# Two-layer graph kernel: separate staging for the feature columns, a second set of adjacency slots in layer 1 over retired memory, more PSUM banks for the first projection, and new slot and load counting

A Trainium2 kernel in raw Bass, reviewed for correctness before it was run.

## The reference

~~~python
import numpy as np
import jax
import jax.numpy as jnp
def _softmax(x, axis=-1):
    return jax.nn.softmax(x, axis=axis)
def _gelu(x):
    return jax.nn.gelu(x, approximate=True)
def _silu(x):
    return jax.nn.silu(x)
def _sigmoid(x):
    return jax.nn.sigmoid(x)
def _layernorm(x, axis=-1, eps=1e-05):
    m = jnp.mean(x, axis=axis, keepdims=True)
    v = jnp.var(x, axis=axis, keepdims=True)
    return (x - m) / jnp.sqrt(v + eps)
def _scatter_add(tgt, idx, src, axis=0):
    return tgt.at[idx].add(src)
def _segment_sum(src, seg, n):
    return jax.ops.segment_sum(src, seg, n)
kernel_name = 'mk_adj_resnorm_d2_adj_r2_64f22c'
def setup_inputs(seed: int=0):
    np.random.seed(seed)
    _w = jnp.asarray
    def _rec_inputs():
        import jax
        import jax.numpy as jnp
        _gk = jax.random.key(seed)
        x = -0.0005207 + 1.001 * jax.random.normal(jax.random.fold_in(_gk, 1), (8192, 128), jnp.float32)
        _a = jax.random.bernoulli(jax.random.fold_in(_gk, 2), 0.000488281, (8192, 8192))
        _a = jnp.logical_or(_a, jnp.swapaxes(_a, -1, -2))
        _a = jnp.logical_or(_a, jnp.eye(8192, dtype=bool))
        _af = _a.astype(jnp.float32)
        _af = _af * jax.random.uniform(jax.random.fold_in(_gk, 3), (8192, 8192), jnp.float32, 0.05, 1)
        adj = _af
        return (x, adj)
    x, adj = _rec_inputs()
    def _L0_gnn_setup():
        import jax, jax.numpy as jnp
        import numpy as np
        N, F, OUT = (4096, 128, 128)
        key = jax.random.key(seed)
        k1, k2, k3, k4 = jax.random.split(key, 4)
        features = jax.random.normal(k1, (N, F), dtype=jnp.float32)
        adj = jax.random.uniform(k2, (N, N), dtype=jnp.float32)
        gain = float(np.sqrt(2.0))
        b_n = gain * np.sqrt(6.0 / (F + F))
        neigh_W = jax.random.uniform(k3, (F, F), dtype=jnp.float32, minval=-b_n, maxval=b_n)
        b_l = gain * np.sqrt(6.0 / (2 * F + OUT))
        lin_W = jax.random.uniform(k4, (OUT, 2 * F), dtype=jnp.float32, minval=-b_l, maxval=b_l)
        return {'features': features, 'adj': adj, 'neigh_W': neigh_W, 'lin_W': lin_W}
    _L0_gnn_all = _L0_gnn_setup()
    _L0_gnn_in = {k: v for k, v in _L0_gnn_all.items() if k in ('neigh_W', 'lin_W')}
    del _L0_gnn_all
    def _L1_gnn_setup():
        import jax, jax.numpy as jnp
        import numpy as np
        N_NODES = 8192
        D_FEAT = 128
        key = jax.random.key(seed)
        k1, k2, k3, k4 = jax.random.split(key, 4)
        X = jax.random.normal(k1, (N_NODES, D_FEAT), dtype=jnp.float32)
        A_hat = jax.random.uniform(k2, (N_NODES, N_NODES), dtype=jnp.float32) / N_NODES
        w = jax.random.uniform(k3, (N_NODES,), dtype=jnp.float32)
        W_agg = jax.random.normal(k4, (D_FEAT, D_FEAT), dtype=jnp.float32) / np.sqrt(D_FEAT)
        return {'X': X, 'A_hat': A_hat, 'w': w, 'W_agg': W_agg}
    _L1_gnn_all = _L1_gnn_setup()
    _L1_gnn_in = {k: v for k, v in _L1_gnn_all.items() if k in ('w', 'W_agg')}
    del _L1_gnn_all
    return {'x': x, 'adj': adj, 'L0_gnn_neigh_W': _L0_gnn_in['neigh_W'], 'L0_gnn_lin_W': _L0_gnn_in['lin_W'], 'L1_gnn_w': _L1_gnn_in['w'], 'L1_gnn_W_agg': _L1_gnn_in['W_agg']}
def reference(x, adj, L0_gnn_neigh_W, L0_gnn_lin_W, L1_gnn_w, L1_gnn_W_agg):
    import jax
    import jax.numpy as jnp
    def _L0_gnn_ref(features, adj, neigh_W, lin_W):
        import jax, jax.numpy as jnp
        import numpy as np
        N, F, OUT = (4096, 128, 128)
        h = features @ neigh_W.T
        deg = adj.sum(axis=1, keepdims=True) + 1.0
        h = adj @ h / deg
        z = jnp.concatenate([features, h], axis=-1) @ lin_W.T
        return z
    def _L1_gnn_ref(X, A_hat, w, W_agg):
        import jax, jax.numpy as jnp
        import numpy as np
        N_NODES = 8192
        D_FEAT = 128
        agg = jnp.matmul(jnp.matmul(A_hat, X), W_agg)
        agg = jax.nn.relu(agg)
        s = jax.nn.sigmoid(w)[:, None]
        return s * agg + (1.0 - s) * X
    x = _layernorm(x + _L0_gnn_ref(x, adj, L0_gnn_neigh_W, L0_gnn_lin_W), axis=-1)
    x = _layernorm(x + _L1_gnn_ref(x, adj, L1_gnn_w, L1_gnn_W_agg), axis=-1)
    return x
_drawn_inputs = setup_inputs
def setup_inputs(seed=0):
    import zlib
    import numpy as np
    out = dict(_drawn_inputs(seed))
    spreads = {}
    factors = {}
    for name, (base, spread) in spreads.items():
        noise = np.random.default_rng([zlib.crc32(name.encode()), seed]).standard_normal(out[name].shape)
        drawn = base * np.exp(spread * noise) if base else spread * noise
        out[name] = jnp.asarray(drawn.astype(out[name].dtype))
    for name, factor in factors.items():
        out[name] = (out[name] * factor).astype(out[name].dtype)
    return out
~~~

## The kernel before

This version passed the check below.

~~~python
from contextlib import ExitStack
import concourse.bass as bass
from concourse import mybir
ALU = mybir.AluOpType
ACT = mybir.ActivationFunctionType
F32 = mybir.dt.float32
F32R = mybir.dt.float32r
P = 128
NODES = 8192
FEAT = 128
LAST = FEAT - 1
BLOCK = 512
CHUNKS = NODES // P
BLOCKS = NODES // BLOCK
SUBS = BLOCK // P
TILE_CHUNKS = SUBS
TILES = CHUNKS // TILE_CHUNKS
TILE_COLS = TILE_CHUNKS * BLOCK
RING = 4
PIECE_CHUNKS = 2
PIECE_COLS = PIECE_CHUNKS * BLOCK
TILE_PIECES = TILE_CHUNKS // PIECE_CHUNKS
HI_BUFS = 4
LO_BUFS = 2
QUARTERS = NODES // TILE_COLS
BANK_CHUNKS = 2
H_FILLS = CHUNKS // BANK_CHUNKS
QUARTER_FILLS = H_FILLS // QUARTERS
H_BANKS = 3
EPS = 1e-5
MOST_SHARED = 8
GROUPS = [(b, b + 1, b) for b in range(MOST_SHARED)] + [(MOST_SHARED, BLOCKS, MOST_SHARED)]
FIRST_SHARING = 1
LOOP_FIRST = MOST_SHARED
ACT_STEPS = {4: "copy sums", 6: "copy partial", 8: "part", 14: "std", 18: "x1 hi"}
PE_TURN = 1
DVE_STEPS = {1: "add partial", 2: "residual", 3: "inverse", 4: "y", 5: "moments", 7: "normalise", 9: "x1 lo"}
PARTIAL_LOAD = 6
def graph_two_layers(nc, adj_tiles, xT, neigh_W, lin_WT, w_nodes, W_agg, partials, out):
    with ExitStack() as ctx:
        def sb(name, shape, dt=F32):
            return ctx.enter_context(nc.sbuf_tensor(name, shape, dt))
        def bank(name):
            return ctx.enter_context(nc.psum_tensor(name, [P, BLOCK], F32))
        def sem(name):
            return ctx.enter_context(nc.semaphore(name))
        ring = sb("ring", [P, RING, TILE_COLS])
        adj_hi = sb("adj_hi", [P, HI_BUFS, PIECE_COLS], F32R)
        adj_lo = sb("adj_lo", [P, LO_BUFS, TILE_COLS], F32R)
        h_hi = sb("h_hi", [P, CHUNKS, FEAT], F32R)
        h_lo = sb("h_lo", [P, CHUNKS, FEAT], F32R)
        x1_hi = sb("x1_hi", [P, CHUNKS, FEAT], F32R)
        x1_lo = sb("x1_lo", [P, CHUNKS, FEAT], F32R)
        neigh_w = sb("neigh_w", [P, FEAT])
        lin_w = sb("lin_w", [P, 2, FEAT])
        agg_w = sb("agg_w", [P, FEAT])
        w_sb = sb("w_sb", [P, CHUNKS])
        ident = sb("ident", [P, FEAT])
        g_raw = sb("g_raw", [P, FEAT])
        first_w = sb("first_w", [P, 2, FEAT])
        gate = sb("gate", [P, CHUNKS])
        keep = sb("keep", [P, CHUNKS])
        sumT = sb("sumT", [P, BLOCK])
        partial_out = sb("partial_out", [P, BLOCK])
        partial_in = sb("partial_in", [P, BLOCK])
        part = sb("part", [P, SUBS, FEAT])
        y = sb("y", [P, SUBS, FEAT])
        eps = sb("eps", [P, 1])
        inv_deg = sb("inv_deg", [P, SUBS])
        deg1 = sb("deg1", [P, SUBS])
        stats = sb("stats", [P, SUBS, 6])
        moments = sb("moments", [P, SUBS, 2])
        std = sb("std", [P, SUBS])
        rstd = sb("rstd", [P, SUBS])
        acc = [bank("acc0"), bank("acc1")]
        acc_partial = bank("acc_partial")
        turned = bank("turned")
        h_ps = [bank(f"h_ps{n}") for n in range(H_BANKS)]
        turned_v = turned[:, :].rearrange("p (s f) -> p s f", s=SUBS)
        weights_in = sem("weights_in")
        late_in = sem("late_in")
        quarter_in = [sem(f"quarter_in{q}") for q in range(QUARTERS)]
        tile_in = [sem(f"tile_in{r}") for r in range(RING)]
        partial_stored = sem("partial_stored")
        partial_loaded = sem("partial_loaded")
        out_done = sem("out_done")
        ident_zero = sem("ident_zero")
        ident_made = sem("ident_made")
        ones_made = sem("ones_made")
        eps_made = sem("eps_made")
        g_summed = sem("g_summed")
        g_copied = sem("g_copied")
        g_shifted = sem("g_shifted")
        self_made = sem("self_made")
        gate_made = sem("gate_made")
        keep_made = sem("keep_made")
        h_summed = sem("h_summed")
        h_hi_made = sem("h_hi_made")
        h_lo_made = sem("h_lo_made")
        hi_made = sem("hi_made")
        lo_made = sem("lo_made")
        hi_used = sem("hi_used")
        tile_used = sem("tile_used")
        sum_copied = sem("sum_copied")
        sum_added = sem("sum_added")
        partial_copied = sem("partial_copied")
        turned_made = sem("turned_made")
        part_made = sem("part_made")
        deg_made = sem("deg_made")
        inv_made = sem("inv_made")
        residual_made = sem("residual_made")
        y_made = sem("y_made")
        stats_made = sem("stats_made")
        moments_made = sem("moments_made")
        std_made = sem("std_made")
        rstd_made = sem("rstd_made")
        normed_made = sem("normed_made")
        x1_hi_made = sem("x1_hi_made")
        x1_lo_made = sem("x1_lo_made")
        def all_blocks(engine, step):
            for layer in range(2):
                for first, end, shared in GROUPS:
                    if first < LOOP_FIRST:
                        for b in range(first, end):
                            step(layer, b, shared, b % 2)
                    else:
                        with engine.Fori(0, (end - first) // 2) as pair:
                            step(layer, pair * 2 + first, shared, 0)
                            step(layer, pair * 2 + (first + 1), shared, 1)
        def before(layer, b):
            if isinstance(b, int) and b == 0:
                return None if layer == 0 else (0, BLOCKS - 1)
            return layer, b - 1
        def number(layer, b):
            return b + layer * BLOCKS if layer else b
        def shares(b):
            return not isinstance(b, int) or b >= FIRST_SHARING
        def tile_order(layer, shared):
            return list(range(shared, TILES)) + (list(range(shared)) if layer == 0 else [])
        def tiles_before(layer, b, shared, per=1):
            if layer == 0:
                return b * (TILES // per)
            done = BLOCKS * TILES
            for first, end, s in GROUPS:
                if s == shared:
                    break
                done += (end - first) * (TILES - s)
            return b * ((TILES - shared) // per) + (done - first * (TILES - shared)) // per
        def buffer_of(layer, b, shared, n, count, per=1):
            done = tiles_before(layer, b, shared) if isinstance(b, int) else 0
            return (done * per + n) % count
        def slot_loads(layer, b, shared, t):
            if isinstance(b, int):
                return (tiles_before(layer, b, shared) + t) // RING + 1
            return tiles_before(layer, b, shared, RING) + (t // RING + 1)
        block = ctx.enter_context(nc.Block())
        @block.sync
        def _(sp):
            sp.dma_start(neigh_w[:, :], neigh_W).then_inc(weights_in, 16)
            sp.dma_start(lin_w[:, :, :], lin_WT).then_inc(weights_in, 16)
            for q in range(QUARTERS):
                sp.dma_start(ring[:, q, :], xT[:, q * TILE_COLS:(q + 1) * TILE_COLS]).then_inc(quarter_in[q], 16)
            sp.dma_start(agg_w[:, :], W_agg).then_inc(late_in, 16)
            sp.dma_start(w_sb[:, :], w_nodes).then_inc(late_in, 16)
            def load_block(layer, b, shared, parity):
                if layer == 1 and isinstance(b, int) and b == FIRST_SHARING:
                    sp.wait_ge(partial_stored, 16 * (BLOCKS - FIRST_SHARING))
                for t, tile in enumerate(tile_order(layer, shared)):
                    if before(layer, b) is None and t < RING:
                        sp.wait_ge(h_summed, (t + 1) * QUARTER_FILLS)
                    else:
                        sp.wait_ge(lo_made, tiles_before(layer, b, shared) + (t - RING + 1))
                    slot = buffer_of(layer, b, shared, t, RING)
                    sp.dma_start(ring[:, slot, :], adj_tiles[b * TILES + tile, :, :]).then_inc(tile_in[slot], 16)
                    if layer == 1 and shares(b) and t == PARTIAL_LOAD:
                        sp.wait_ge(sum_added, b)
                        sp.dma_start(partial_in[:, :], partials[b - FIRST_SHARING, :, :]).then_inc(partial_loaded, 16)
            all_blocks(sp, load_block)
        @block.gpsimd
        def _(pool):
            nc.gpsimd.memset(ident[:, :], 0.0).then_inc(ident_zero, 1)
            nc.gpsimd.memset(eps[:, :], EPS).then_inc(eps_made, 1)
            nc.gpsimd.memset(h_hi[:, :, LAST:FEAT].bitcast(F32), 1.0)
            nc.gpsimd.memset(h_lo[:, :, LAST:FEAT].bitcast(F32), 0.0).then_inc(ones_made, 1)
            pool.wait_ge(ident_zero, 1)
            nc.gpsimd.affine_select(out=ident[:, :], in_=ident[:, :], compare_op=ALU.not_equal, fill=1.0, base=0,
                                    pattern=[[-1, FEAT]], channel_multiplier=1).then_inc(ident_made, 1)
            with pool.Fori(0, BLOCKS - FIRST_SHARING) as n:
                pool.wait_ge(partial_copied, n + 1)
                pool.dma_start(partials[n, :, :], partial_out[:, :]).then_inc(partial_stored, 16)
            pool.wait_ge(partial_stored, 16 * (BLOCKS - FIRST_SHARING))
            with pool.Fori(0, BLOCKS) as b:
                pool.wait_ge(normed_made, b + (BLOCKS + 1))
                pool.dma_start(out[:, bass.ds(b * SUBS, SUBS), :], y[:, :, :]).then_inc(out_done, 16)
            pool.wait_ge(out_done, 16 * BLOCKS)
        @block.scalar
        def _(act):
            act.wait_ge(g_summed, 1)
            nc.scalar.copy(g_raw[:, :], turned[:, 0:FEAT]).then_inc(g_copied, 1)
            for c in range(H_FILLS):
                act.wait_ge(h_summed, c + 1)
                src = h_ps[c % H_BANKS][:, :].rearrange("p (c w f) -> p c w f", c=BANK_CHUNKS, w=2)
                chunks = slice(c * BANK_CHUNKS, (c + 1) * BANK_CHUNKS)
                nc.scalar.copy(h_hi[:, chunks, 0:LAST], src[:, :, 0, 0:LAST])
                nc.scalar.copy(x1_hi[:, chunks, :], src[:, :, 1, :]).then_inc(h_hi_made, 1)
            act.wait_ge(late_in, 32)
            nc.scalar.activation(gate[:, :], w_sb[:, :], ACT.Sigmoid).then_inc(gate_made, 1)
            act.wait_ge(eps_made, 1)
            def finish(layer, b, step, tiles_done):
                n = number(layer, b)
                if step == "copy sums" and layer == 0:
                    act.wait_ge(tile_used, tiles_done)
                    if not (isinstance(b, int) and b == 0):
                        act.wait_ge(turned_made, n)
                    nc.scalar.copy(sumT[:, :], acc_of(b)[:, :]).then_inc(sum_copied, 1)
                elif step == "copy partial" and layer == 0 and shares(b):
                    if not (isinstance(b, int) and b == FIRST_SHARING):
                        act.wait_ge(partial_stored, (b - FIRST_SHARING) * 16)
                    nc.scalar.copy(partial_out[:, :], acc_partial[:, :]).then_inc(partial_copied, 1)
                elif step == "part" and layer == 1:
                    act.wait_ge(turned_made, n + 1)
                    for s in range(SUBS):
                        done = nc.scalar.activation(part[:, s, :], turned_v[:, s, :], ACT.Relu,
                                                    scale=gate[:, bass.ds(b * SUBS + s, 1)])
                    done.then_inc(part_made, 1)
                elif step == "std":
                    act.wait_ge(moments_made, n + 1)
                    nc.scalar.activation(std[:, :], moments[:, :, 1], ACT.Sqrt, bias=eps[:, :]).then_inc(std_made, 1)
                elif step == "x1 hi" and layer == 0:
                    act.wait_ge(normed_made, n + 1)
                    nc.scalar.copy(x1_hi[:, bass.ds(b * SUBS, SUBS), :], y[:, :, :]).then_inc(x1_hi_made, 1)
            parity_now = [0]
            def acc_of(b):
                return acc[1 - parity_now[0]]
            def round_block(layer, b, shared, parity):
                parity_now[0] = parity
                tiles_done = tiles_before(layer, b, shared)
                for j in range(len(tile_order(layer, shared)) * TILE_PIECES):
                    t, half = j // TILE_PIECES, j % TILE_PIECES
                    slot = buffer_of(layer, b, shared, t, RING)
                    if half == 0:
                        act.wait_ge(tile_in[slot], slot_loads(layer, b, shared, t) * 16)
                    if before(layer, b) is not None or j >= HI_BUFS:
                        act.wait_ge(hi_used, tiles_done * TILE_PIECES + (j - HI_BUFS + 1))
                        if half == 0:
                            act.wait_ge(lo_made, tiles_done + (t - HI_BUFS // TILE_PIECES + 1))
                    nc.scalar.copy(adj_hi[:, buffer_of(layer, b, shared, j, HI_BUFS, TILE_PIECES), :],
                                   ring[:, slot, half * PIECE_COLS:(half + 1) * PIECE_COLS]).then_inc(hi_made, 1)
                    if before(layer, b) is not None and j in ACT_STEPS:
                        finish(*before(layer, b), ACT_STEPS[j], tiles_done)
            all_blocks(act, round_block)
            for step in ACT_STEPS.values():
                finish(1, BLOCKS - 1, step, None)
        @block.vector
        def _(dve):
            dve.wait_ge(g_copied, 1)
            nc.vector.tensor_scalar(first_w[:, 0, :], g_raw[:, :], g_raw[:, LAST:FEAT], None, ALU.subtract).then_inc(g_shifted, 1)
            dve.wait_ge(ident_made, 1)
            dve.wait_ge(weights_in, 32)
            nc.vector.tensor_tensor(first_w[:, 1, :], lin_w[:, 0, :], ident[:, :], ALU.add).then_inc(self_made, 1)
            for c in range(H_FILLS):
                dve.wait_ge(h_hi_made, c + 1)
                src = h_ps[c % H_BANKS][:, :].rearrange("p (c w f) -> p c w f", c=BANK_CHUNKS, w=2)
                chunks = slice(c * BANK_CHUNKS, (c + 1) * BANK_CHUNKS)
                nc.vector.tensor_tensor(h_lo[:, chunks, 0:LAST], src[:, :, 0, 0:LAST],
                                        h_hi[:, chunks, 0:LAST].bitcast(F32), ALU.subtract)
                nc.vector.tensor_tensor(x1_lo[:, chunks, :], src[:, :, 1, :],
                                        x1_hi[:, chunks, :].bitcast(F32), ALU.subtract).then_inc(h_lo_made, 1)
            dve.wait_ge(gate_made, 1)
            nc.vector.tensor_scalar(keep[:, :], gate[:, :], -1.0, 2.0, ALU.mult, ALU.add).then_inc(keep_made, 1)
            dve.wait_ge(keep_made, 1)
            def finish(layer, b, parity, step, tiles_done):
                n = number(layer, b)
                nodes = bass.ds(b * SUBS, SUBS)
                if step == "add partial" and layer == 1:
                    dve.wait_ge(tile_used, tiles_done)
                    dve.wait_ge(turned_made, n)
                    if shares(b):
                        dve.wait_ge(partial_loaded, (b - FIRST_SHARING + 1) * 16)
                        nc.vector.tensor_tensor(sumT[:, :], acc[parity][:, :], partial_in[:, :], ALU.add).then_inc(sum_added, 1)
                    else:
                        nc.vector.tensor_copy(sumT[:, :], acc[parity][:, :]).then_inc(sum_added, 1)
                elif step == "residual":
                    if layer == 0 and isinstance(b, int) and b == 0:
                        dve.wait_ge(h_lo_made, H_FILLS)
                    if layer == 1 and isinstance(b, int) and b == 0:
                        dve.wait_ge(x1_lo_made, BLOCKS)
                    elif layer == 1:
                        dve.wait_ge(out_done, b * 16)
                    nc.vector.tensor_tensor(y[:, :, :], x1_hi[:, nodes, :].bitcast(F32),
                                            x1_lo[:, nodes, :].bitcast(F32), ALU.add).then_inc(residual_made, 1)
                elif step == "inverse" and layer == 0:
                    dve.wait_ge(turned_made, n + 1)
                    nc.vector.tensor_scalar(deg1[:, :], turned_v[:, :, LAST], 1.0, None, ALU.add).then_inc(deg_made, 1)
                    dve.wait_ge(deg_made, b + 1)
                    nc.vector.reciprocal(inv_deg[:, :], deg1[:, :]).then_inc(inv_made, 1)
                elif step == "y":
                    dve.wait_ge(residual_made, n + 1)
                    if layer == 0:
                        dve.wait_ge(inv_made, b + 1)
                        for s in range(SUBS):
                            done = nc.vector.scalar_tensor_tensor(out=y[:, s, 0:LAST], in0=turned_v[:, s, 0:LAST],
                                                                  scalar=inv_deg[:, s:s + 1], in1=y[:, s, 0:LAST],
                                                                  op0=ALU.mult, op1=ALU.add)
                    else:
                        dve.wait_ge(part_made, b + 1)
                        for s in range(SUBS):
                            done = nc.vector.scalar_tensor_tensor(out=y[:, s, :], in0=y[:, s, :],
                                                                  scalar=keep[:, bass.ds(b * SUBS + s, 1)],
                                                                  in1=part[:, s, :], op0=ALU.mult, op1=ALU.add)
                    done.then_inc(y_made, 1)
                    dve.wait_ge(y_made, n + 1)
                    for s in range(SUBS):
                        done = nc.vector.bn_stats(stats[:, s, :], y[:, s, :])
                    done.then_inc(stats_made, 1)
                elif step == "moments":
                    for s in range(SUBS):
                        done = nc.vector.bn_aggr(moments[:, s, :], stats[:, s, :])
                    done.then_inc(moments_made, 1)
                elif step == "normalise":
                    dve.wait_ge(std_made, n + 1)
                    nc.vector.reciprocal(rstd[:, :], std[:, :]).then_inc(rstd_made, 1)
                    dve.wait_ge(rstd_made, n + 1)
                    for s in range(SUBS):
                        done = nc.vector.tensor_scalar(y[:, s, :], y[:, s, :], moments[:, s, 0:1],
                                                       rstd[:, s:s + 1], ALU.subtract, ALU.mult)
                    done.then_inc(normed_made, 1)
                elif step == "x1 lo" and layer == 0:
                    dve.wait_ge(x1_hi_made, b + 1)
                    nc.vector.tensor_tensor(x1_lo[:, nodes, :], y[:, :, :],
                                            x1_hi[:, nodes, :].bitcast(F32), ALU.subtract).then_inc(x1_lo_made, 1)
            def split_block(layer, b, shared, parity):
                tiles_done = tiles_before(layer, b, shared)
                for t in range(len(tile_order(layer, shared))):
                    hi_at = buffer_of(layer, b, shared, t * TILE_PIECES, HI_BUFS, TILE_PIECES)
                    step = DVE_STEPS.get(t) if before(layer, b) is not None else None
                    dve.wait_ge(hi_made, (tiles_done + (t + 1)) * TILE_PIECES)
                    if before(layer, b) is not None or t >= LO_BUFS:
                        dve.wait_ge(tile_used, tiles_done + (t - LO_BUFS + 1))
                    if step == "moments":
                        dve.wait_ge(stats_made, number(layer, b))
                    nc.vector.tensor_tensor(adj_lo[:, buffer_of(layer, b, shared, t, LO_BUFS), :],
                                            ring[:, buffer_of(layer, b, shared, t, RING), :],
                                            adj_hi[:, hi_at:hi_at + TILE_PIECES, :].bitcast(F32).rearrange("p a n -> p (a n)"),
                                            ALU.subtract).then_inc(lo_made, 1)
                    if step is not None:
                        finish(*before(layer, b), 1 - parity, step, tiles_done)
            all_blocks(dve, split_block)
            for step in DVE_STEPS.values():
                if step == "moments":
                    dve.wait_ge(stats_made, 2 * BLOCKS)
                finish(1, BLOCKS - 1, 1, step, ALL_TILES)
        @block.tensor
        def _(pe):
            pe.wait_ge(weights_in, 32)
            nc.tensor.matmul(turned[:, 0:FEAT], neigh_w[:, :], lin_w[:, 1, :], start=True, stop=True).then_inc(g_summed, 1)
            pe.wait_ge(g_shifted, 1)
            pe.wait_ge(self_made, 1)
            for c in range(H_FILLS):
                if c % QUARTER_FILLS == 0:
                    pe.wait_ge(quarter_in[c // QUARTER_FILLS], 16)
                if c >= H_BANKS:
                    pe.wait_ge(h_lo_made, c - H_BANKS + 1)
                for s in range(BANK_CHUNKS):
                    at = (c % QUARTER_FILLS) * BANK_CHUNKS * P + s * P
                    done = nc.tensor.matmul(h_ps[c % H_BANKS][:, s * 2 * FEAT:(s + 1) * 2 * FEAT],
                                            ring[:, c // QUARTER_FILLS, at:at + P],
                                            first_w[:, :, :].rearrange("p w f -> p (w f)"), start=True, stop=True)
                done.then_inc(h_summed, 1)
            pe.wait_ge(ones_made, 1)
            def finish(layer, b):
                n = number(layer, b)
                if layer == 0:
                    pe.wait_ge(sum_copied, b + 1)
                else:
                    pe.wait_ge(sum_added, b + 1)
                if isinstance(b, int) and b == 0 and layer == 1:
                    pe.wait_ge(late_in, 32)
                if not (isinstance(b, int) and b == 0 and layer == 0):
                    pe.wait_ge(y_made, n)
                for s in range(SUBS):
                    if layer == 0:
                        done = nc.tensor.transpose(turned_v[:, s, :], sumT[:, s * P:(s + 1) * P], ident[:, :])
                    else:
                        done = nc.tensor.matmul(turned_v[:, s, :], sumT[:, s * P:(s + 1) * P], agg_w[:, :],
                                                start=True, stop=True)
                done.then_inc(turned_made, 1)
            def sum_block(layer, b, shared, parity):
                tiles_done = tiles_before(layer, b, shared)
                order = tile_order(layer, shared)
                if not isinstance(b, int) or b >= 2:
                    pe.wait_ge(sum_added if layer else sum_copied, b - 1)
                elif layer == 1:
                    pe.wait_ge(sum_copied, BLOCKS - 1 + b)
                for t, tile in enumerate(order):
                    feats = [(acc[parity], *((x1_hi, x1_lo) if layer else (h_hi, h_lo)), t == 0, t == len(order) - 1)]
                    if layer == 0 and tile < shared:
                        feats.append((acc_partial, x1_hi, x1_lo, tile == 0, tile == shared - 1))
                        if tile == 0 or tile == shared - 1:
                            pe.wait_ge(x1_lo_made, shared if tile == shared - 1 else shared - 1)
                        if tile == 0:
                            if not (isinstance(b, int) and b == FIRST_SHARING):
                                pe.wait_ge(partial_copied, b - FIRST_SHARING)
                    if layer == 1 and isinstance(b, int) and b == 0 and tile in (0, TILES - 1):
                        pe.wait_ge(x1_lo_made, BLOCKS - 1 if tile == 0 else BLOCKS)
                    for half in range(TILE_PIECES):
                        j = t * TILE_PIECES + half
                        hi_buf = buffer_of(layer, b, shared, j, HI_BUFS, TILE_PIECES)
                        chunk = tile * TILE_CHUNKS + half * PIECE_CHUNKS
                        if before(layer, b) is None:
                            pe.wait_ge(h_lo_made, (chunk + PIECE_CHUNKS) // BANK_CHUNKS)
                        pe.wait_ge(hi_made, tiles_done * TILE_PIECES + (j + 1))
                        for bank_, feat_hi, feat_lo, first, _ in feats:
                            for k in range(PIECE_CHUNKS):
                                hi = adj_hi[:, hi_buf, k * BLOCK:(k + 1) * BLOCK]
                                nc.tensor.matmul(bank_[:, :], feat_hi[:, chunk + k, :], hi,
                                                 start=(first and half + k == 0), stop=False)
                                done = nc.tensor.matmul(bank_[:, :], feat_lo[:, chunk + k, :], hi, start=False, stop=False)
                        done.then_inc(hi_used, 1)
                    pe.wait_ge(lo_made, tiles_done + (t + 1))
                    lo_buf = buffer_of(layer, b, shared, t, LO_BUFS)
                    for bank_, feat_hi, _, _, last in feats:
                        for k in range(TILE_CHUNKS):
                            done = nc.tensor.matmul(bank_[:, :], feat_hi[:, tile * TILE_CHUNKS + k, :],
                                                    adj_lo[:, lo_buf, k * BLOCK:(k + 1) * BLOCK], start=False,
                                                    stop=(last and k == TILE_CHUNKS - 1))
                    done.then_inc(tile_used, 1)
                    if t == PE_TURN and before(layer, b) is not None:
                        finish(*before(layer, b))
            all_blocks(pe, sum_block)
            finish(1, BLOCKS - 1)
ALL_TILES = sum((end - first) * (2 * TILES - shared) for first, end, shared in GROUPS)
def kernel(x, adj, L0_gnn_neigh_W, L0_gnn_lin_W, L1_gnn_w, L1_gnn_W_agg):
    import numpy as np
    import concourse.bacc as bacc
    from concourse.bass_utils import run_bass_kernel_spmd
    adj = np.asarray(adj)
    tiles = adj.reshape(BLOCKS, BLOCK, TILES, TILE_CHUNKS, P).transpose(0, 2, 4, 3, 1)
    arrays = {
        "adj_tiles": np.ascontiguousarray(tiles).reshape(BLOCKS * TILES, P, TILE_COLS),
        "xT": np.ascontiguousarray(np.asarray(x).T),
        "neigh_W": np.ascontiguousarray(L0_gnn_neigh_W),
        "lin_WT": np.ascontiguousarray(np.asarray(L0_gnn_lin_W).T.reshape(2, FEAT, FEAT).transpose(1, 0, 2)),
        "w_nodes": np.ascontiguousarray(np.asarray(L1_gnn_w).reshape(CHUNKS, P).T),
        "W_agg": np.ascontiguousarray(L1_gnn_W_agg),
    }
    nc = bacc.Bacc("TRN2", target_bir_lowering=False, num_devices=1)
    args = [nc.dram_tensor(name, a.shape, mybir.dt.from_np(a.dtype), kind="ExternalInput").ap()
            for name, a in arrays.items()]
    partials = nc.dram_tensor("partials", (BLOCKS - FIRST_SHARING, P, BLOCK), F32).ap()
    out = nc.dram_tensor("out", (P, CHUNKS, FEAT), F32, kind="ExternalOutput").ap()
    graph_two_layers(nc, *args, partials, out)
    r = run_bass_kernel_spmd(nc, [arrays], core_ids=[0])
    return np.ascontiguousarray(r.results[0]["out"].transpose(1, 0, 2)).reshape(NODES, FEAT)
~~~

## The change

The feature columns move out of the adjacency ring into memory that `adj_hi` and `adj_lo` use later, so the first adjacency tiles can load while the projection still runs. The two halves of `h` are interleaved by chunk, so the second half of the chunks forms one contiguous region. Once the last layer-0 block has finished with that region, it serves as four more ring slots for layer 1. The projection also borrows two idle accumulators to rotate over five banks, and the gate is computed at the start from its own semaphore.

~~~diff
--- before.py
+++ after.py
@@ -16,8 +16,9 @@
 TILE_CHUNKS = SUBS
 TILES = CHUNKS // TILE_CHUNKS
 TILE_COLS = TILE_CHUNKS * BLOCK
 RING = 4
+LATE_SLOTS = 4
 PIECE_CHUNKS = 2
 PIECE_COLS = PIECE_CHUNKS * BLOCK
 TILE_PIECES = TILE_CHUNKS // PIECE_CHUNKS
 HI_BUFS = 4
@@ -25,9 +26,9 @@
 QUARTERS = NODES // TILE_COLS
 BANK_CHUNKS = 2
 H_FILLS = CHUNKS // BANK_CHUNKS
 QUARTER_FILLS = H_FILLS // QUARTERS
-H_BANKS = 3
+H_BANKS = 5
 EPS = 1e-5
 MOST_SHARED = 8
 GROUPS = [(b, b + 1, b) for b in range(MOST_SHARED)] + [(MOST_SHARED, BLOCKS, MOST_SHARED)]
 FIRST_SHARING = 1
@@ -44,12 +45,17 @@
             return ctx.enter_context(nc.psum_tensor(name, [P, BLOCK], F32))
         def sem(name):
             return ctx.enter_context(nc.semaphore(name))
         ring = sb("ring", [P, RING, TILE_COLS])
+        with nc.sbuf_tensor("x_cols", [P, QUARTERS, TILE_COLS], F32) as x_cols:
+            pass
         adj_hi = sb("adj_hi", [P, HI_BUFS, PIECE_COLS], F32R)
         adj_lo = sb("adj_lo", [P, LO_BUFS, TILE_COLS], F32R)
-        h_hi = sb("h_hi", [P, CHUNKS, FEAT], F32R)
-        h_lo = sb("h_lo", [P, CHUNKS, FEAT], F32R)
+        with nc.sbuf_tensor("h_first_half", [P, CHUNKS // 2, 2, FEAT], F32):
+            with nc.sbuf_tensor("late_ring", [P, LATE_SLOTS, TILE_COLS], F32) as late_ring:
+                pass
+        h = sb("h", [P, CHUNKS, 2, FEAT], F32R)
+        h_hi, h_lo = h[:, :, 0, :], h[:, :, 1, :]
         x1_hi = sb("x1_hi", [P, CHUNKS, FEAT], F32R)
         x1_lo = sb("x1_lo", [P, CHUNKS, FEAT], F32R)
         neigh_w = sb("neigh_w", [P, FEAT])
         lin_w = sb("lin_w", [P, 2, FEAT])
@@ -74,14 +80,15 @@
         rstd = sb("rstd", [P, SUBS])
         acc = [bank("acc0"), bank("acc1")]
         acc_partial = bank("acc_partial")
         turned = bank("turned")
-        h_ps = [bank(f"h_ps{n}") for n in range(H_BANKS)]
+        h_ps = [bank(f"h_ps{n}") for n in range(H_BANKS - 2)] + [acc[1], acc_partial]
         turned_v = turned[:, :].rearrange("p (s f) -> p s f", s=SUBS)
         weights_in = sem("weights_in")
         late_in = sem("late_in")
         quarter_in = [sem(f"quarter_in{q}") for q in range(QUARTERS)]
-        tile_in = [sem(f"tile_in{r}") for r in range(RING)]
+        tile_in = [sem(f"tile_in{r}") for r in range(RING + LATE_SLOTS)]
+        gates_in = sem("gates_in")
         partial_stored = sem("partial_stored")
         partial_loaded = sem("partial_loaded")
         out_done = sem("out_done")
         ident_zero = sem("ident_zero")
@@ -145,34 +152,42 @@
                 if s == shared:
                     break
                 done += (end - first) * (TILES - s)
             return b * ((TILES - shared) // per) + (done - first * (TILES - shared)) // per
+        def known_before(layer, b, shared):
+            return tiles_before(layer, b if isinstance(b, int) else LOOP_FIRST, shared)
         def buffer_of(layer, b, shared, n, count, per=1):
-            done = tiles_before(layer, b, shared) if isinstance(b, int) else 0
-            return (done * per + n) % count
-        def slot_loads(layer, b, shared, t):
-            if isinstance(b, int):
-                return (tiles_before(layer, b, shared) + t) // RING + 1
-            return tiles_before(layer, b, shared, RING) + (t // RING + 1)
+            return (known_before(layer, b, shared) * per + n) % count
+        def slot_of(layer, b, shared, t):
+            slots = RING + LATE_SLOTS * layer
+            at = known_before(layer, b, shared) + t - layer * BLOCKS * TILES
+            slot = at % slots
+            memory = ring[:, slot, :] if slot < RING else late_ring[:, slot - RING, :]
+            loads = at // slots + 1 + (BLOCKS * TILES // RING if layer and slot < RING else 0)
+            if not isinstance(b, int):
+                blocks_loads = (TILES if layer == 0 else TILES - shared) // slots
+                loads = b * blocks_loads + (loads - LOOP_FIRST * blocks_loads)
+            return slot, memory, loads
         block = ctx.enter_context(nc.Block())
         @block.sync
         def _(sp):
             sp.dma_start(neigh_w[:, :], neigh_W).then_inc(weights_in, 16)
             sp.dma_start(lin_w[:, :, :], lin_WT).then_inc(weights_in, 16)
+            sp.dma_start(w_sb[:, :], w_nodes).then_inc(gates_in, 16)
             for q in range(QUARTERS):
-                sp.dma_start(ring[:, q, :], xT[:, q * TILE_COLS:(q + 1) * TILE_COLS]).then_inc(quarter_in[q], 16)
+                sp.dma_start(x_cols[:, q, :], xT[:, q * TILE_COLS:(q + 1) * TILE_COLS]).then_inc(quarter_in[q], 16)
             sp.dma_start(agg_w[:, :], W_agg).then_inc(late_in, 16)
-            sp.dma_start(w_sb[:, :], w_nodes).then_inc(late_in, 16)
             def load_block(layer, b, shared, parity):
                 if layer == 1 and isinstance(b, int) and b == FIRST_SHARING:
                     sp.wait_ge(partial_stored, 16 * (BLOCKS - FIRST_SHARING))
                 for t, tile in enumerate(tile_order(layer, shared)):
-                    if before(layer, b) is None and t < RING:
-                        sp.wait_ge(h_summed, (t + 1) * QUARTER_FILLS)
-                    else:
-                        sp.wait_ge(lo_made, tiles_before(layer, b, shared) + (t - RING + 1))
-                    slot = buffer_of(layer, b, shared, t, RING)
-                    sp.dma_start(ring[:, slot, :], adj_tiles[b * TILES + tile, :, :]).then_inc(tile_in[slot], 16)
+                    slot, memory, _ = slot_of(layer, b, shared, t)
+                    if layer == 1 and isinstance(b, int) and b == 0 and RING <= t < RING + LATE_SLOTS:
+                        sp.wait_ge(tile_used, (BLOCKS - 1) * TILES + TILES // 2)
+                    elif not (before(layer, b) is None and t < RING):
+                        back = RING if layer == 0 or (isinstance(b, int) and b == 0 and t < RING) else RING + LATE_SLOTS
+                        sp.wait_ge(lo_made, tiles_before(layer, b, shared) + (t - back + 1))
+                    sp.dma_start(memory, adj_tiles[b * TILES + tile, :, :]).then_inc(tile_in[slot], 16)
                     if layer == 1 and shares(b) and t == PARTIAL_LOAD:
                         sp.wait_ge(sum_added, b)
                         sp.dma_start(partial_in[:, :], partials[b - FIRST_SHARING, :, :]).then_inc(partial_loaded, 16)
             all_blocks(sp, load_block)
@@ -194,18 +209,18 @@
                 pool.dma_start(out[:, bass.ds(b * SUBS, SUBS), :], y[:, :, :]).then_inc(out_done, 16)
             pool.wait_ge(out_done, 16 * BLOCKS)
         @block.scalar
         def _(act):
+            act.wait_ge(gates_in, 16)
+            nc.scalar.activation(gate[:, :], w_sb[:, :], ACT.Sigmoid).then_inc(gate_made, 1)
             act.wait_ge(g_summed, 1)
             nc.scalar.copy(g_raw[:, :], turned[:, 0:FEAT]).then_inc(g_copied, 1)
             for c in range(H_FILLS):
                 act.wait_ge(h_summed, c + 1)
                 src = h_ps[c % H_BANKS][:, :].rearrange("p (c w f) -> p c w f", c=BANK_CHUNKS, w=2)
                 chunks = slice(c * BANK_CHUNKS, (c + 1) * BANK_CHUNKS)
                 nc.scalar.copy(h_hi[:, chunks, 0:LAST], src[:, :, 0, 0:LAST])
                 nc.scalar.copy(x1_hi[:, chunks, :], src[:, :, 1, :]).then_inc(h_hi_made, 1)
-            act.wait_ge(late_in, 32)
-            nc.scalar.activation(gate[:, :], w_sb[:, :], ACT.Sigmoid).then_inc(gate_made, 1)
             act.wait_ge(eps_made, 1)
             def finish(layer, b, step, tiles_done):
                 n = number(layer, b)
                 if step == "copy sums" and layer == 0:
@@ -236,17 +251,17 @@
                 parity_now[0] = parity
                 tiles_done = tiles_before(layer, b, shared)
                 for j in range(len(tile_order(layer, shared)) * TILE_PIECES):
                     t, half = j // TILE_PIECES, j % TILE_PIECES
-                    slot = buffer_of(layer, b, shared, t, RING)
+                    slot, memory, loads = slot_of(layer, b, shared, t)
                     if half == 0:
-                        act.wait_ge(tile_in[slot], slot_loads(layer, b, shared, t) * 16)
+                        act.wait_ge(tile_in[slot], loads * 16)
                     if before(layer, b) is not None or j >= HI_BUFS:
                         act.wait_ge(hi_used, tiles_done * TILE_PIECES + (j - HI_BUFS + 1))
                         if half == 0:
                             act.wait_ge(lo_made, tiles_done + (t - HI_BUFS // TILE_PIECES + 1))
                     nc.scalar.copy(adj_hi[:, buffer_of(layer, b, shared, j, HI_BUFS, TILE_PIECES), :],
-                                   ring[:, slot, half * PIECE_COLS:(half + 1) * PIECE_COLS]).then_inc(hi_made, 1)
+                                   memory[:, half * PIECE_COLS:(half + 1) * PIECE_COLS]).then_inc(hi_made, 1)
                     if before(layer, b) is not None and j in ACT_STEPS:
                         finish(*before(layer, b), ACT_STEPS[j], tiles_done)
             all_blocks(act, round_block)
             for step in ACT_STEPS.values():
@@ -339,9 +354,9 @@
                         dve.wait_ge(tile_used, tiles_done + (t - LO_BUFS + 1))
                     if step == "moments":
                         dve.wait_ge(stats_made, number(layer, b))
                     nc.vector.tensor_tensor(adj_lo[:, buffer_of(layer, b, shared, t, LO_BUFS), :],
-                                            ring[:, buffer_of(layer, b, shared, t, RING), :],
+                                            slot_of(layer, b, shared, t)[1],
                                             adj_hi[:, hi_at:hi_at + TILE_PIECES, :].bitcast(F32).rearrange("p a n -> p (a n)"),
                                             ALU.subtract).then_inc(lo_made, 1)
                     if step is not None:
                         finish(*before(layer, b), 1 - parity, step, tiles_done)
@@ -363,9 +378,9 @@
                     pe.wait_ge(h_lo_made, c - H_BANKS + 1)
                 for s in range(BANK_CHUNKS):
                     at = (c % QUARTER_FILLS) * BANK_CHUNKS * P + s * P
                     done = nc.tensor.matmul(h_ps[c % H_BANKS][:, s * 2 * FEAT:(s + 1) * 2 * FEAT],
-                                            ring[:, c // QUARTER_FILLS, at:at + P],
+                                            x_cols[:, c // QUARTER_FILLS, at:at + P],
                                             first_w[:, :, :].rearrange("p w f -> p (w f)"), start=True, stop=True)
                 done.then_inc(h_summed, 1)
             pe.wait_ge(ones_made, 1)
             def finish(layer, b):
@@ -374,9 +389,9 @@
                     pe.wait_ge(sum_copied, b + 1)
                 else:
                     pe.wait_ge(sum_added, b + 1)
                 if isinstance(b, int) and b == 0 and layer == 1:
-                    pe.wait_ge(late_in, 32)
+                    pe.wait_ge(late_in, 16)
                 if not (isinstance(b, int) and b == 0 and layer == 0):
                     pe.wait_ge(y_made, n)
                 for s in range(SUBS):
                     if layer == 0:
~~~

## The check

The check is the build for the chip, then a run in the instruction-level simulator with its race detector on. The run must end, and the outputs must be finite and agree with the reference within bounds. The ways it can end:

A. it passes
B. a data race: two accesses to the same memory (SBUF, PSUM or DRAM) that nothing orders, a PSUM bank conflict among them
C. a semaphore race: a wait that different increments can meet, or an increment or clear that is not ordered with a wait and can change what the wait sees
D. deadlock or hang: instructions wait on each other for ever, whether the build finds the cycle, the simulator stops, or the run times out
E. NaN or inf turns up in an output or on the way
F. wrong values: finite, but they differ from the reference by more than the check allows
G. a read of memory that was never written or still holds another tile's data, or an access out of bounds
H. the build refuses the kernel: no space, an operand or instruction that the hardware rules do not allow, or a check of the builder such as low-precision accumulation
I. the chip stops the program with an error

## The review, before the run

**Overlays, sizes.** `x_cols` takes 4·2048·4 B = 32 KiB after `ring` and is released. `adj_hi` (16 KiB) and `adj_lo` (16 KiB) then take the same bytes. `h_first_half` (32 chunks · 1 KiB = 32 KiB) plus `late_ring` (32 KiB) equals `h` (64 KiB), so `late_ring` lies exactly over chunks 32..63. Total space does not grow. This relies on a released tensor's address being reused and its handle staying usable.

**`x_cols` against `adj_hi`/`adj_lo`.** PE reads `x_cols` after `quarter_in[q]`, and increments `h_summed` per fill. ACT waits `h_summed` up to 32 in its prologue before its first `adj_hi` write. DVE's first `adj_lo` write waits `hi_made`, which comes after that. The DMA writes are ordered by the same chain.

**`late_ring` against `h`.** This place deserves the least trust. SP waits `tile_used >= 15*16 + 8 = 248` before layer-1 tiles 4..7.
- Block 15 has `shared` = 8, so its order is tiles 8..15, then 0..7.
- Count 248 therefore means tiles 8..15 (chunks 32..63) are finished for the last time.
- Tiles 0..7 read only chunks 0..31 of `h`. The partial sums and layer 1 read `x1_hi` and `x1_lo`.
- The writers of `h` (Pool, ACT, DVE) precede PE through `ones_made`, `h_hi_made` and `h_lo_made`. All of them are therefore ordered before this DMA.

**Slot reuse.**
- Layer 0: `back = 4` asks `lo_made >= at-3`, which is tile `at-4` consumed.
- Layer 1 block 0, t<4: `lo_made >= 253+t` is the layer-0 tile 252+t in that slot.
- From t=8 on: `back = 8` asks 256+t-7, which is tile t-8 consumed.
- `lo_made` implies ACT's read too, because DVE waits both `hi_made` pieces. Each `tile_in[slot]` thus has one DMA in flight.

**Load counts.** Layer 0 gives 64 loads per ring slot.
- Layer 1 adds 64 only for slots below 4. Its first load there is number 65, and number 1 in a late slot.
- At the loop, tiles before are 16+15+…+9 = 100, so t=0 is slot 4, load 13, and t=4 is slot 0, load 13+1+64 = 78.
- In the loop `blocks_loads` is 1, which gives `b + (78-8)` = 78 at b=8. Eight tiles over eight slots keep slot numbers fixed per trip.
- Layer 0's loop gives 4b + t//4 + 1, as needed.

**`buffer_of` in loops.** The base is now `known_before`: 128·2 and 356·2 are 0 modulo 4, and 128 and 356 are even. The buffers match the old ones.

**PSUM.** Seven banks in total. Fill c reuses its bank after `h_lo_made >= c-4`, so DVE has finished fill c-5, and ACT before it. `acc[1]` and `acc_partial` are first used for sums in block 1. Block 0 already made PE wait `h_lo_made` up to (62+2)//2 = 32. Block 0 writes `acc[0]`, which is not in `h_ps`. Each sum opens with `start`, so bits left by the projection do not matter.

**Semaphores moved.** `late_in` now has one DMA and PE waits 16. `gates_in` has one DMA and ACT waits 16. `gate_made` still precedes `keep`.

**Deadlock.** The 248 wait comes after t=3 waited `lo_made` 256, which already needs `tile_used` 254. The `partial_stored` wait at block 1 needs ACT's j=6 in block 0, which needs only tiles 0..3. `PARTIAL_LOAD` = 6 exists in every block, because the shortest has eight tiles. It waits `sum_added >= b`, reached at tile 1 of the same block.

**Layouts and numerics.** `h_hi` and `h_lo` are views with step 256 per chunk and contiguous rows of 128. The Pool column memset and the ACT/DVE writes remain disjoint. The arithmetic is unchanged.

What remains is builder behaviour on released handles, and a rule about overlapping float32/float32r tensors. Nothing shown forbids either.

A 88%, B 4%, C 1%, D 2%, E 1%, F 1%, G 1%, H 2%, I 0%

Forecast: A

## The result

The version passed the check.

## Which parts matter

Each of these was run through the same check:

- the change without its part at lines 169 to 207 (from `if before(layer, b) is None and t < RING:`) of the kernel before: deadlocked ("DeadlockException: Deadlock detected! / simulate(): machine quiescent with 15 timeline(s) still parked — deadlock: /   core 0 I-10644: parked on SemWait { wait: SyncWait { sync_type: semaphore, id: 137, ant_name: Some("partial_copied"), wait_mode: sem_ge_reg, wait_value: None, wait_reg: Some("Pool_tmp_1022") }, receive_overhead_ns: 8 }")

## Why

The version passed, and one run with a part left out deadlocked. That part held the load waits of `load_block` and the start of the ACT program.

**The run with a part left out.** SP still issues `w_sb` on `gates_in`, so `late_in` gets one increment of 16, from `agg_w`. With the old lines back, ACT runs its 32 copy fills, then `act.wait_ge(late_in, 32)`, and only afterwards `round_block`. `finish`, with the `partial_copied` increments, comes later still.

Pool's first loop waits on `partial_copied`. So Pool waits for ACT, and ACT waits for an increment that nobody issues. The message fits: Pool is parked on `Some("partial_copied")`.

The old load lines would also have starved ACT in layer 1, where `slot_of` waits for `tile_in[4]` and the old code fills only `tile_in[0]` to `tile_in[3]`. That stall comes at j=8 of block 0, after the fifteenth partial copy at j=6. Pool would by then have left that loop or be able to. The message therefore points to the earlier stall, though it does not name ACT's wait.

**`late_ring` over `h`.** The interleaved `h` puts chunks 32..63, both halves, under `late_ring`. Block 15 reads tiles 8..15 first, so `tile_used` 240+8 = 248 ends their use. SP's t=3 wait for `lo_made` 256 already implies `tile_used` 254, because DVE waits 240+15-2+1 before that subtraction. The explicit 248 is thus implied by that wait, which SP passes earlier in its program order.

The layout carries the weight. With the former layout, `h_hi` followed by `h_lo`, the same bytes would be all of `h_lo`. Tiles 6 and 7 of block 15 could still be read there once `tile_used` is 254 (not run).

**Slot reuse.** In layer 1, block 0, t<4, `back` is `RING`: `lo_made` 253+t, which is tile 252+t, the last one in that slot. Had `back` been 8 there, SP would wait for 249+t only and could overwrite an unread tile (not run).

**Load counts.** Ring slots carry `BLOCKS * TILES // RING` = 64 loads from layer 0, so their first layer-1 load is the 65th. Without that term ACT's wait would already be met and the copy could read an old tile (not run). In the layer-1 loop, 8 tiles over 8 slots keep slots fixed; at b=8, t=0 is slot 4, load 100//8+1 = 13, and b + (13-8) gives 13.

**`x_cols` under `adj_hi` and `adj_lo`.** ACT passes `act.wait_ge(h_summed, c + 1)` for every fill before its first `adj_hi` write, and DVE writes `adj_lo` after `hi_made`. All PE reads of `x_cols` are over by then.

**Borrowed banks.** `acc[1]` and `acc_partial` first take sums in block 1. Block 0 makes PE wait for `h_lo_made` up to (62+2)//2 = 32, so ACT and DVE have drained every fill.

**Not settled.** The left-out run stops before any adjacency copy, so it tests neither the overlays nor the slot counts. Those rest on the pass and on the counting above. No run shows which single line is needed.

## On a chip

The run shown is in the simulator, and no chip run is shown. The page "DMA: Bandwidth & Descriptors" warns that two transfers in flight on one semaphore can let a wait pass early; by the code, each `tile_in` slot has one load in flight, so that hazard looks closed for those semaphores. Whether the chip agrees on results and timing is open.

## The review in hindsight

The forecast was right. The deciding steps were the count of 248 against block 15's tile order, the 64 carried loads per ring slot, and the line on moved semaphores: "`late_in` now has one DMA and PE waits 16. `gates_in` has one DMA and ACT waits 16." That last line closes the place where the left-out run most likely stops.

One small omission, not an error: the review presents the `tile_used` wait as what orders the late slots. Its deadlock paragraph then says that t=3 "already needs `tile_used` 254", without drawing the conclusion that the 248 wait is implied. It also never says that the interleaved layout of `h` is what makes the reused half safe, though its chunk sizes rely on it. Neither touches the forecast.

## What to carry to other kernels

When a load moves to another semaphore, recount every wait on the old one: in the run with a part left out, `late_in` could reach only 16 against a wait of 32. When a deadlock message names one parked engine, follow its semaphore back to the producer's program and look for an earlier wait that can never be met. Per the DMA skill page, only the full count means that data has landed, so count loads per slot and keep one in flight on each.
